# A change to a kernel

A Trainium2 kernel in Tile for eight cores. Each change is traced through the code before it is run; then its result is given, and at the end why.

## The inputs

From the reference program:

~~~python
kernel_name = 'mk_decoder_preln_d1_seqx_r4_8a57bb'
~~~

The reference program's inputs, by name, type and shape, before any split over the cores:

~~~text
x: bfloat16 [8, 100, 512]
ctx_2048: bfloat16 [8, 361, 512]
L0_attn_w_qkv: bfloat16 [1536, 512]
L0_attn_b_qkv: bfloat16 [1536]
L0_attn_w_out: bfloat16 [512, 512]
L0_attn_b_out: bfloat16 [512]
L0_xattn_Wq: bfloat16 [512, 512]
L0_xattn_bq: bfloat16 [512]
L0_xattn_Wk: bfloat16 [512, 512]
L0_xattn_bk: bfloat16 [512]
L0_xattn_Wv: bfloat16 [512, 512]
L0_xattn_bv: bfloat16 [512]
L0_xattn_Wo: bfloat16 [512, 512]
L0_xattn_bo: bfloat16 [512]
L0_ffn_gate_w: bfloat16 [8, 512]
L0_ffn_gate_b: bfloat16 [8]
L0_ffn_W1: bfloat16 [8, 256, 512]
L0_ffn_W2: bfloat16 [8, 512, 256]
L0_ffn_W3: bfloat16 [8, 256, 512]
L0_ffn_Ws1: bfloat16 [256, 512]
L0_ffn_Ws2: bfloat16 [512, 256]
L0_ffn_Ws3: bfloat16 [256, 512]
~~~

## The kernel

This version passes the check below.

~~~python
import math
import concourse.bass as bass
import concourse.tile as tile
from concourse import mybir
from concourse.kernels.custom_comms.operand import DstId, remote_transfer
from concourse.libnrt import (
    TRN2_NUM_CORES_PER_NODE,
    PhysicalAddress,
    get_dma_mask_from_physical,
    logical_to_physical_core_id,
)
BF = mybir.dt.bfloat16
F32 = mybir.dt.float32
ALU = mybir.AluOpType
ACT = mybir.ActivationFunctionType
AX = mybir.AxisListType
ET = mybir.EngineType
T = 100
C = 361
CP = 363
D = 512
E = 8
NEG = -1.0e30
EPS = 1e-5
LIMIT = 40.0
SC = 1.0 / math.sqrt(32.0)
KC = [(0, 121), (121, 120), (241, 120)]
BAT = ("core_a", "core_b", "hbm")
def input_shard_spec():
    return {"x": (BAT, None, None), "ctx_2048": (BAT, None, None)}
def gather_to_rank0(tc, every, mine):
    n = TRN2_NUM_CORES_PER_NODE
    def phys(lg, node4):
        return logical_to_physical_core_id(lg, node4, trn_type="TRN2")
    alike = all(phys(lg, 0) == phys(lg, 1) for lg in range(n))
    with tc.collective(replica_groups=[list(range(8))], shared_outs=[every[:]], sems=1) as cc:
        sem = cc.sems[0]
        for arm in tc.SwitchCoreId([ET.Pool], n=n if alike else 4 * n):
            lg = arm.logical % n
            rank = lg % 8
            ids = [phys(lg - rank + r, arm.node_id_4) for r in range(8)]
            masks = [get_dma_mask_from_physical(p, ids[0]) for p in ids]
            pa = PhysicalAddress.from_phys(ids[0])
            cc.remote_dma_fused(
                [
                    remote_transfer(
                        dst_ids=[DstId(rid=pa.rid, pnc=pa.pnc)],
                        dma_engine_mask=masks[rank],
                        remote_sem=sem.sem,
                        src=mine[:],
                        dst=every[:, rank, :],
                    )
                ]
            )
            if rank == 0:
                cc.wait_inc(sem, sum(bin(m).count("1") for m in masks), acquire=[every[:]])
def kernel(tc, ins, outs):
    nc = tc.nc
    out = outs[0]
    ins = {k: (v[:] if len(v.shape) == 1 else v[:, :] if len(v.shape) == 2 else v[:, :, :]) for k, v in ins.items()}
    with (
        tc.sbuf_pool(name="w", bufs=1) as wp,
        tc.sbuf_pool(name="sb", bufs=1) as sb,
        tc.sbuf_pool(name="rot", bufs=2) as rot,
        tc.psum_pool(name="ps", bufs=1) as ps,
    ):
        ops = []
        def at(t, fn):
            ops.append((t, len(ops), fn))
        cnt = [0]
        def bk(shape, dt=F32):
            return pst("b", shape, dt, 6)
        def pst(tag, shape, dt=F32, bufs=1):
            cnt[0] += 1
            return ps.tile(shape, dt, name=f"{tag}{cnt[0]}", tag=tag, bufs=bufs)
        def mm(o, l, r, st, sp=False):
            nc.tensor.matmul(o, lhsT=l, rhs=r, start=st, stop=sp, skip_group_check=True)
        def rg(t, g):
            return t[32 * g : 32 * g + 32]
        def wtile(name, rows, cols):
            return wp.tile([128, cols // 128, rows], BF, name=name)
        P = {}
        with tc.manual_schedule(engines={ET.PE, ET.Activation, ET.DVE, ET.Pool, ET.SP}):
            x = sb.tile([T, D], BF, name="x")
            nc.sync.dma_start(out=x[:], in_=ins["x"][0])
            def wT(name, src, rows, cols, eng=nc.sync):
                t = wtile(name, rows, cols)
                eng.dma_start_transpose(out=t[:], in_=src)
                return t
            wk = wT("wk", ins["L0_attn_w_qkv"][512:1024, :], 512, 512)
            nc.scalar.preload_act_table_set("natural_log_exp_and_others")
            wq = wT("wq", ins["L0_attn_w_qkv"][0:512, :], 512, 512)
            ctx = sb.tile([121, 3, D], BF, name="ctx")
            wv = wT("wv", ins["L0_attn_w_qkv"][1024:1536, :], 512, 512)
            wo = wT("wo", ins["L0_attn_w_out"], 512, 512)
            xk = wT("xk", ins["L0_xattn_Wk"], 512, 512)
            xq = wT("xq", ins["L0_xattn_Wq"], 512, 512)
            xv = wT("xv", ins["L0_xattn_Wv"], 512, 512)
            xo = wT("xo", ins["L0_xattn_Wo"], 512, 512)
            ws1 = wT("ws1", ins["L0_ffn_Ws1"], 256, 512)
            ws3 = wT("ws3", ins["L0_ffn_Ws3"], 256, 512)
            ws2 = wT("ws2", ins["L0_ffn_Ws2"], 512, 256)
            w1, w3, w2 = {}, {}, {}
            order = [nc.alloc_registers(f"order{k}", engines=[ET.SP]) for k in range(E)]
            nsp = nc.alloc_registers("n_sp", engines=[ET.SP])
            def slot_load(k):
                e = bass.ds(P["order", k], 1)
                w1[k] = wT(f"w1_{k}", ins["L0_ffn_W1"][e].rearrange("a i d -> (a i) d"), 256, 512)
                w3[k] = wT(f"w3_{k}", ins["L0_ffn_W3"][e].rearrange("a i d -> (a i) d"), 256, 512)
                w2[k] = wT(f"w2_{k}", ins["L0_ffn_W2"][e].rearrange("a d i -> (a d) i"), 512, 256)
            ident = sb.tile([128, 128], BF, name="ident")
            nc.gpsimd.memset(ident[:], 1.0)
            nc.gpsimd.affine_select(
                out=ident[:], in_=ident[:], compare_op=ALU.is_equal, fill=0.0, base=0,
                pattern=[[-1, 128]], channel_multiplier=1,
            )
            ones = sb.tile([128, 128], BF, name="ones")
            nc.vector.memset(ones[:], 1.0)
            zeros = sb.tile([128, D], BF, name="zeros")
            nc.vector.memset(zeros[:], 0.0)
            B1 = sb.tile([128, D], BF, name="B1")
            nc.vector.memset(B1[:], 0.0)
            B = sb.tile([128, D], BF, name="B")
            nc.vector.memset(B[:], 0.0)
            gb = sb.tile([128, E], BF, name="gb")
            nc.gpsimd.dma_start(out=gb[:], in_=ins["L0_ffn_gate_b"].partition_broadcast(128))
            iop = sb.tile([128, 1], mybir.dt.int32, name="iop")
            nc.gpsimd.iota(iop[:], pattern=[[0, 1]], base=0, channel_multiplier=1)
            nc.gpsimd.dma_start(out=B1[0:3, :], in_=ins["L0_attn_b_qkv"].rearrange("(a n) -> a n", a=3))
            mkq = sb.tile([T, T], BF, name="mkq")
            nc.gpsimd.memset(mkq[:], 0.0)
            nc.gpsimd.affine_select(
                out=mkq[:], in_=mkq[:], compare_op=ALU.is_ge, fill=NEG, base=0,
                pattern=[[1, T]], channel_multiplier=-1,
            )
            ctxT = sb.tile([128, 4, CP], BF, name="ctxT")
            dw = sb.tile([T, 128], BF, name="dw")
            stdz = sb.tile([128, T], BF, name="stdz")
            mine = sb.tile([128, D], BF, name="mine")
            every = sb.tile([128, 8, D], BF, name="every")
            nc.gpsimd.memset(every[:], 0.0)
            gw = sb.tile([8, D], BF, name="gw")
            def ctxload(j):
                o, n = KC[j]
                nc.gpsimd.dma_start(out=ctx[0:n, j, :], in_=ins["ctx_2048"][0, o : o + n, :])
            def bload(row, nm):
                nc.gpsimd.dma_start(out=B[row : row + 1, :], in_=ins[nm].rearrange("(a n) -> a n", a=1))
            bload(3, "L0_attn_b_out")
            bload(5, "L0_xattn_bo")
            bload(32, "L0_xattn_bq")
            ctxload(0)
            nc.gpsimd.memset(ctxT[:], 0.0)
            ctxload(1)
            nc.gpsimd.memset(dw[:], 0.0)
            nc.gpsimd.memset(stdz[:], 0.0)
            nc.gpsimd.memset(mine[:], 0.0)
            ctxload(2)
            bvB = sb.tile([121, D], BF, name="bvB")
            nc.gpsimd.dma_start(out=bvB[:], in_=ins["L0_xattn_bv"].partition_broadcast(121))
            nc.gpsimd.dma_start(out=gw[:], in_=ins["L0_ffn_gate_w"])
            bm4 = sb.tile([128, 4], F32, name="bm4")
            nc.vector.tensor_reduce(
                out=bm4[:], in_=ident[:].rearrange("p (g c) -> p g c", g=4), axis=AX.X, op=ALU.add
            )
            bm = sb.tile([128, 4, T], BF, name="bm")
            nc.vector.tensor_copy(out=bm[:], in_=bm4[:].unsqueeze(2).to_broadcast([128, 4, T]))
            sel8 = sb.tile([128, 8, 128], BF, name="sel8")
            nc.vector.tensor_copy(out=sel8[:], in_=ident[:, 0:8].unsqueeze(2).to_broadcast([128, 8, 128]))
            gtop = sb.tile([128, E], F32, name="gtop")
            gidx = sb.tile([128, E], mybir.dt.uint32, name="gidx")
            gidf = sb.tile([128, E], F32, name="gidf")
            iopf = sb.tile([128, 1], F32, name="iopf")
            gcan = sb.tile([128, E], F32, name="gcan")
            gnf = sb.tile([128, 1], F32, name="gnf")
            gn = sb.tile([128, 1], mybir.dt.int32, name="gn")
            selE = sb.tile([128, E], F32, name="selE")
            selS = sb.tile([128, E, 128], BF, name="selS")
            def experts_order():
                nc.vector.max(out=gtop[:], in_=gb[:])
                nc.vector.tensor_scalar(
                    out=gcan[:], in0=gtop[:], scalar1=1.01, scalar2=gtop[:, 1:2], op0=ALU.add, op1=ALU.is_ge
                )
                nc.vector.tensor_reduce(out=gnf[:], in_=gcan[:], axis=AX.X, op=ALU.add)
                nc.vector.tensor_copy(out=gn[:], in_=gnf[:])
                nc.vector.max_index(out=gidx[:], in_max=gtop[:], in_values=gb[:])
            at(5.5, experts_order)
            def slot_sel():
                nc.gpsimd.tensor_copy(out=gidf[:], in_=gidx[:])
                nc.gpsimd.tensor_copy(out=iopf[:], in_=iop[:])
                nc.gpsimd.tensor_scalar(out=selE[:], in0=gidf[:], scalar1=iopf[:], scalar2=None, op0=ALU.is_equal)
                nc.gpsimd.tensor_copy(out=selS[:], in_=selE[:].unsqueeze(2).to_broadcast([128, E, 128]))
            at(15.0, slot_sel)
            nreg = nc.alloc_registers("n", engines=[ET.PE, ET.Activation, ET.DVE, ET.Pool, ET.SP])
            by_eng = {r.engine: r for r in nreg}
            def n_load(eng):
                nc.reg_load(by_eng[eng], gn[0:1, 0:1])
            at(5.6, lambda: n_load(ET.Activation))
            at(21.99, lambda: n_load(ET.PE))
            at(15.35, lambda: n_load(ET.DVE))
            at(15.2, lambda: n_load(ET.Pool))
            def sp_regs():
                nc.reg_load([next(iter(r)) for r in order], gidx[0:1, 0:8])
                n_load(ET.SP)
                for k in range(E):
                    P["order", k] = nc.snap(order[k], engines=[ET.SP], donate=True, min_val=0, max_val=E - 1)
                slot_load(0)
                slot_load(1)
            at(10.0, sp_regs)
            st = sb.tile([T, 6], F32, name="st")
            mv = sb.tile([T, 2], F32, name="mv")
            l1 = sb.tile([T, 1], F32, name="l1")
            rs1 = sb.tile([T, 1], F32, name="rs1")
            xn = sb.tile([T, D], BF, name="xn")
            xT = sb.tile([128, 4, T], BF, name="xT")
            def f():
                nc.vector.bn_stats(out=st[:], in_=x[:])
                nc.vector.bn_aggr(out=mv[:], in_=st[:])
                nc.scalar.activation(l1[:], mv[:, 1:2], ACT.Ln, bias=EPS)
                nc.scalar.activation(rs1[:], l1[:], ACT.Exp, scale=-0.5)
                nc.vector.tensor_scalar(
                    out=xn[:], in0=x[:], scalar1=mv[:, 0:1], scalar2=rs1[:], op0=ALU.subtract, op1=ALU.mult
                )
                for hf in range(2):
                    pt = bk([128, 2, T], BF)
                    for k in range(2):
                        kk = 2 * hf + k
                        nc.tensor.transpose(pt[:, k, :], xn[:, 128 * kk : 128 * kk + 128], ident[0:T, 0:T])
                    if hf:
                        nc.scalar.copy(xT[:, 2:4], pt[:])
                    else:
                        nc.vector.tensor_copy(out=xT[:, 0:2], in_=pt[:])
            at(2.2, f)
            def warm(n, w=400):
                if "warm" not in P:
                    P["warm"] = pst("y", [128, D])
                for _ in range(n):
                    mm(P["warm"][:, 0:w], zeros[:, 0:128], zeros[:, 0:w], True, True)
            at(0.5, lambda: warm(7))
            at(5.75, lambda: warm(2))
            at(5.95, lambda: warm(1))
            at(6.15, lambda: warm(1))
            at(6.3, lambda: warm(1))
            qz = sb.tile([128, 4, 4, T], BF, name="qz")
            kT = sb.tile([128, 4, T], BF, name="kT")
            pT = sb.tile([T, 4, 4, T], BF, name="pT")
            v = sb.tile([T, D], BF, name="v")
            def kproj():
                pk = bk([128, 4, T])
                for c in range(4):
                    for k in range(4):
                        mm(pk[:, c, :], wk[:, k, 128 * c : 128 * c + 128], xT[:, k, :], k == 0, k == 3)
                nc.scalar.copy(kT[:], pk[:])
            def qproj(c):
                pq = bk([128, T])
                for k in range(4):
                    mm(pq[:], wq[:, k, 128 * c : 128 * c + 128], xT[:, k, :], k == 0)
                mm(pq[:], B1[:, 128 * c : 128 * c + 128], sel8[:, 0, 0:T], False, True)
                nc.vector.tensor_tensor(
                    out=qz[:, c], in0=pq[:].unsqueeze(1).to_broadcast([128, 4, T]), in1=bm[:], op=ALU.mult
                )
            def sview(c):
                return P["s", c][:]
            def smask(c):
                P["s", c] = bk([T, 4, T])
                mm(sview(c), ident[0:T, 0:T], mkq[:].unsqueeze(1).to_broadcast([T, 4, T]), True)
            def sself(c):
                mm(sview(c), kT[:, c, :], qz[:, c], False, True)
                nc.scalar.activation(pT[:, c], sview(c), ACT.Exp, scale=SC)
            def vproj(i):
                if i == 0:
                    P["v"] = bk([T, D])
                if i < 4:
                    mm(P["v"][:], xT[:, i, :], wv[:, i, :], i == 0)
                else:
                    mm(P["v"][:], sel8[:, 2, 0:T], B1[:], False, True)
                    nc.vector.tensor_copy(out=v[:], in_=P["v"][:])
            for c in range(4):
                at(2.0 + 0.01 * c, lambda c=c: smask(c))
            at(4.8, kproj)
            at(5.70, lambda: qproj(0))
            at(5.80, lambda: qproj(1))
            at(5.90, lambda: qproj(2))
            at(6.00, lambda: sself(0))
            at(6.10, lambda: qproj(3))
            at(6.20, lambda: sself(1))
            at(6.40, lambda: sself(2))
            at(6.50, lambda: (vproj(0), vproj(1)))
            at(6.60, lambda: sself(3))
            at(6.70, lambda: (vproj(2), vproj(3)))
            at(6.75, lambda: vproj(4))
            def f():
                XT = P["XT"] = pst("xt", [128, 4, T])
                for o in range(4):
                    mm(XT[:, o, :], x[:, 128 * o : 128 * o + 128], ident[0:T, 0:T], o == 0)
                for o in range(4):
                    mm(XT[:, o, :], B[:, 128 * o : 128 * o + 128], sel8[:, 3, 0:T], False)
            at(9.45, f)
            aT = sb.tile([128, 4, T], BF, name="aT")
            LR = sb.tile([128, 4, 2, T], F32, name="LR")
            gx = sb.tile([128, 2, 4], F32, name="gx")
            def guard(i):
                for m, op in enumerate((ALU.max, ALU.min)):
                    nc.vector.tensor_reduce(
                        out=gx[:, m, i : i + 1], in_=LR[:, i].rearrange("p a t -> p (a t)"), axis=AX.X, op=op
                    )
            def recip(p, on_act, i):
                S = P["S", p]
                r = P["r", p] = rot.tile([128, 2, T], F32, name="r", bufs=4)
                if on_act:
                    lr = LR[:, i]
                    nc.scalar.activation(lr, S[:], ACT.Ln)
                    nc.scalar.activation(r[:], lr, ACT.Exp, scale=-1.0)
                else:
                    nc.vector.reciprocal(r[:], S[:])
            def nmul(p, dst):
                nc.vector.tensor_tensor(
                    out=dst[:, 2 * p : 2 * p + 2, :], in0=P["U", p][:], in1=P["r", p][:], op=ALU.mult
                )
            def sum1(c):
                if c % 2 == 0:
                    P["S", c // 2] = bk([128, 2, T])
                for g in range(4):
                    mm(rg(P["S", c // 2], g)[:, c % 2, :], ones[0:T, 0:32], pT[:, c, g, :], True, True)
            def pv1(c):
                if c % 2 == 0:
                    P["U", c // 2] = bk([128, 2, T])
                for g in range(4):
                    h = 4 * c + g
                    mm(rg(P["U", c // 2], g)[:, c % 2, :], v[:, 32 * h : 32 * h + 32], pT[:, c, g, :], True, True)
            def out1(c):
                for o in range(4):
                    mm(P["XT"][:, o, :], wo[:, c, 128 * o : 128 * o + 128], aT[:, c, :], False, c == 3)
            at(6.55, lambda: (sum1(0), sum1(1)))
            at(6.61, lambda: recip(0, True, 0))
            at(6.76, lambda: (sum1(2), sum1(3)))
            at(6.77, lambda: recip(1, True, 1))
            for c in range(4):
                at(10.0 + 0.1 * c, lambda c=c: pv1(c))
                if c % 2:
                    at(10.01 + 0.1 * c, lambda c=c: nmul(c // 2, aT))
                at(10.7 + 0.1 * c, lambda c=c: out1(c))
            k2 = sb.tile([128, 4, CP], BF, name="k2")
            v2 = sb.tile([121, 3, D], BF, name="v2")
            def ctxtr(j):
                o, n = KC[j]
                p = bk([128, 4, 122], BF)
                for k in range(4):
                    nc.tensor.transpose(p[:, k, 0:n], ctx[0:n, j, 128 * k : 128 * k + 128], ident[0:n, 0:n])
                if j < 2:
                    nc.vector.tensor_copy(out=ctxT[:, :, 121 * j : 121 * j + n], in_=p[:, :, 0:n])
                else:
                    nc.scalar.copy(ctxT[:, :, 121 * j : 121 * j + n], p[:, :, 0:n])
            at(9.47, lambda: ctxtr(0))
            at(10.3, lambda: ctxtr(1))
            at(10.63, lambda: ctxtr(2))
            def k2proj(c):
                p = bk([128, CP])
                for k in range(4):
                    mm(p[:], xk[:, k, 128 * c : 128 * c + 128], ctxT[:, k, :], k == 0, k == 3)
                if c in (1, 2):
                    nc.scalar.copy(k2[:, c, :], p[:])
                else:
                    nc.vector.tensor_copy(out=k2[:, c, :], in_=p[:])
            at(11.3, lambda: k2proj(0))
            at(11.6, lambda: k2proj(1))
            at(11.8, lambda: k2proj(2))
            def v2proj(j, k):
                if k == 0:
                    P["v2", j] = bk([121, D])
                p = P["v2", j]
                mm(p[:], ctxT[:, k, 121 * j : 121 * j + 121], xv[:, k, :], k == 0, k == 3)
                if k == 3:
                    nc.vector.tensor_tensor(out=v2[:, j, :], in0=p[:], in1=bvB[:], op=ALU.add)
            xb = [sb.tile([128, 4, T], BF, name=f"xb{i}") for i in range(2)]
            xcT = [sb.tile([128, 4, T], BF, name=f"xcT{i}") for i in range(2)]
            sq = [sb.tile([128, 4, T], BF, name=f"sq{i}") for i in range(2)]
            ln = [sb.tile([128, T], F32, name=f"ln{i}") for i in range(2)]
            rstd = [sb.tile([128, T], F32, name=f"rstd{i}") for i in range(2)]
            mrep = [sb.tile([128, T], BF, name=f"mrep{i}") for i in range(2)]
            onesd = sb.tile([128, 128], BF, name="onesd")
            at(1.0, lambda: nc.gpsimd.memset(onesd[:], 1.0 / D))
            msq = [sb.tile([128, T], F32, name=f"msq{i}") for i in range(2)]
            var = [sb.tile([128, T], F32, name=f"var{i}") for i in range(2)]
            def lnA(i):
                XT = P["XT"]
                mp = P["mp"] = bk([128, T])
                for hf in range(2):
                    hs = slice(2 * hf, 2 * hf + 2)
                    nc.scalar.copy(xb[i][:, hs], XT[:, hs])
                    nc.vector.tensor_tensor(out=sq[i][:, hs], in0=xb[i][:, hs], in1=xb[i][:, hs], op=ALU.mult)
                    for o in (2 * hf, 2 * hf + 1):
                        mm(mp[:], onesd[:], xb[i][:, o, :], o == 0, o == 3)
                nc.scalar.copy(mrep[i][:], mp[:])
                nc.scalar.activation(msq[i][:], mp[:], ACT.Square)
            def lnB(i):
                ss = bk([128, T])
                for o in range(4):
                    mm(ss[:], onesd[:], sq[i][:, o, :], o == 0, o == 3)
                nc.vector.tensor_tensor(out=var[i][:], in0=ss[:], in1=msq[i][:], op=ALU.subtract)
                nc.vector.tensor_scalar(out=var[i][:], in0=var[i][:], scalar1=0.0, scalar2=None, op0=ALU.max)
                nc.scalar.activation(ln[i][:], var[i][:], ACT.Ln, bias=EPS)
                nc.scalar.activation(rstd[i][:], ln[i][:], ACT.Exp, scale=-0.5)
                nc.vector.tensor_tensor(
                    out=xcT[i][:], in0=xb[i][:], in1=mrep[i][:].unsqueeze(1).to_broadcast([128, 4, T]), op=ALU.subtract
                )
            rm = sb.tile([128, 4, T], F32, name="rm")
            qz2 = sb.tile([128, 4, 4, T], BF, name="qz2")
            pT2 = sb.tile([121, 12, 4, T], BF, name="pT2")
            aT2 = sb.tile([128, 4, T], BF, name="aT2")
            at(11.5, lambda: lnA(0))
            def f():
                lnB(0)
                nc.scalar.activation(stdz[32:33, :], ln[0][32:33, :], ACT.Exp, scale=0.5)
                nc.vector.tensor_tensor(
                    out=rm[:], in0=bm[:], in1=rstd[0][:].unsqueeze(1).to_broadcast([128, 4, T]), op=ALU.mult
                )
            at(11.7, f)
            def q2proj(c):
                pq = bk([128, T])
                for k in range(4):
                    mm(pq[:], xq[:, k, 128 * c : 128 * c + 128], xcT[0][:, k, :], k == 0)
                mm(pq[:], B[:, 128 * c : 128 * c + 128], stdz[:], False, True)
                nc.vector.tensor_tensor(
                    out=qz2[:, c], in0=pq[:].unsqueeze(1).to_broadcast([128, 4, T]), in1=rm[:], op=ALU.mult
                )
            def xs(n):
                c, j = divmod(n, 3)
                s = bk([121, 4, T])
                mm(s[:], k2[:, c, 121 * j : 121 * j + 121], qz2[:, c], True, True)
                nc.scalar.activation(pT2[:, n], s[:], ACT.Exp, scale=SC)
            def pv2(c):
                if c % 2 == 0:
                    P["U", c // 2] = bk([128, 2, T])
                for j, (_, n) in enumerate(KC):
                    for g in range(4):
                        h = 4 * c + g
                        mm(
                            rg(P["U", c // 2], g)[:, c % 2, :], v2[0:n, j, 32 * h : 32 * h + 32],
                            pT2[0:n, 3 * c + j, g, :], j == 0, j == 2,
                        )
            def sum2(c):
                if c % 2 == 0:
                    P["S", c // 2] = bk([128, 2, T])
                for j, (_, n) in enumerate(KC):
                    for g in range(4):
                        mm(
                            rg(P["S", c // 2], g)[:, c % 2, :], ones[0:n, 0:32], pT2[0:n, 3 * c + j, g, :], j == 0, j == 2
                        )
            def out2(c):
                if c == 0:
                    for o in range(4):
                        mm(P["XT"][:, o, :], B[:, 128 * o : 128 * o + 128], sel8[:, 5, 0:T], False)
                for o in range(4):
                    mm(P["XT"][:, o, :], xo[:, c, 128 * o : 128 * o + 128], aT2[:, c, :], False, c == 3)
            V = [(lambda j=j, k=k: v2proj(j, k)) for j in range(3) for k in range(4)]
            X = [(lambda n=n: xs(n)) for n in range(12)]
            seq = [
                *[(lambda c=c: q2proj(c)) for c in range(4)],
                X[0], lambda: k2proj(3), X[1], X[2], V[0], X[3], V[1], X[4], V[2], V[3], X[5],
                lambda: sum2(0), V[4], X[6], V[5], V[6], X[7], V[7], X[8], lambda: sum2(1), lambda: recip(0, False, 2),
                V[8], V[9], X[9], V[10], V[11], X[10], X[11], lambda: sum2(2), lambda: (pv2(0), pv2(1)), lambda: nmul(0, aT2),
                lambda: sum2(3), lambda: recip(1, True, 3), lambda: pv2(2), lambda: out2(0), lambda: out2(1), lambda: pv2(3),
                lambda: nmul(1, aT2), lambda: out2(2), lambda: out2(3),
            ]
            for i, fn in enumerate(seq):
                at(15.0 + 0.01 * i, fn)
            def yinit():
                y = P["y"] = pst("y", [T, D])
                mm(y[:], ident[0:T, 0:T], x[:], True)
                mm(y[:], sel8[:, 3, 0:T], B[:], False)
                mm(y[:], sel8[:, 5, 0:T], B[:], False)
            at(7.5, yinit)
            at(21.95, lambda: [mm(P["y"][:], aT[:, c, :], wo[:, c, :], False) for c in range(4)])
            at(22.05, lambda: [mm(P["y"][:], aT2[:, c, :], xo[:, c, :], False) for c in range(4)])
            x2T = sb.tile([128, 4, T], BF, name="x2T")
            at(21.9, lambda: lnA(1))
            def f():
                lnB(1)
                for hf in range(2):
                    nc.vector.tensor_tensor(
                        out=x2T[:, 2 * hf : 2 * hf + 2, :], in0=xcT[1][:, 2 * hf : 2 * hf + 2, :],
                        in1=rstd[1][:].unsqueeze(1).to_broadcast([128, 2, T]), op=ALU.mult,
                    )
            at(22.0, f)
            gwT = sb.tile([128, 4, 8], BF, name="gwT")
            def f():
                pg = bk([128, 4, 8], BF)
                for k in range(4):
                    nc.tensor.transpose(pg[:, k, :], gw[0:8, 128 * k : 128 * k + 128], ident[0:8, 0:8])
                nc.scalar.copy(gwT[:], pg[:])
            at(11.0, f)
            gm = sb.tile([T, 1], F32, name="gm")
            ge = sb.tile([T, E], F32, name="ge")
            gs = sb.tile([T, 1], F32, name="gs")
            gr = sb.tile([T, 1], F32, name="gr")
            sc = sb.tile([T, E], F32, name="sc")
            bi = sb.tile([T, E], F32, name="bi")
            top = sb.tile([T, 8], F32, name="top")
            dwT = sb.tile([128, T], BF, name="dwT")
            dwB = sb.tile([128, E, T], BF, name="dwB")
            def gate():
                pl = bk([128, 512])
                for k in range(4):
                    mm(pl[0:T, 0:E], x2T[:, k, :], gwT[:, k, :], k == 0, k == 3)
                nc.vector.tensor_reduce(out=gm[:], in_=pl[0:T, 0:E], axis=AX.X, op=ALU.max, negate=True)
                nc.scalar.activation(ge[:], pl[0:T, 0:E], ACT.Exp, bias=gm[:], accum_out=gs[:])
                nc.scalar.preload_act_table_set("silu_and_others")
                nc.vector.reciprocal(gr[:], gs[:])
                nc.vector.tensor_scalar(out=sc[:], in0=ge[:], scalar1=gr[:], scalar2=None, op0=ALU.mult)
                nc.vector.tensor_tensor(out=bi[:], in0=sc[:], in1=gb[0:T], op=ALU.add)
                nc.vector.max(out=top[:], in_=bi[:])
                nc.vector.scalar_tensor_tensor(
                    out=dw[:, 0:E], in0=bi[:], scalar=top[:, 1:2], in1=sc[:], op0=ALU.is_ge, op1=ALU.mult
                )
            at(23.0, gate)
            gok = sb.tile([128, 2], BF, name="gok")
            gcnt = sb.tile([1, 1], mybir.dt.int32, name="gcnt")
            at(22.9, lambda: nc.scalar.activation(LR[:, 2], P["r", 0][:], ACT.Ln))
            for i in range(4):
                at(24.95 + 0.01 * i, lambda i=i: guard(i))
            def guard_end():
                ok = gx[:, :, 0]
                nc.vector.tensor_reduce(out=ok[:, 0:1], in_=gx[:, 0], axis=AX.X, op=ALU.max)
                nc.vector.tensor_reduce(out=ok[:, 1:2], in_=gx[:, 1], axis=AX.X, op=ALU.min)
                nc.vector.tensor_scalar(out=gok[:, 0:1], in0=ok[:, 0:1], scalar1=LIMIT, scalar2=None, op0=ALU.is_lt)
                nc.vector.tensor_scalar(out=gok[:, 1:2], in0=ok[:, 1:2], scalar1=-LIMIT, scalar2=None, op0=ALU.is_gt)
                pc = bk([128, 512])
                for m in range(2):
                    mm(pc[0:1, 0:1], gok[:, m : m + 1], ones[:, 0:1], m == 0, m == 1)
                nc.vector.tensor_copy(out=gcnt[:], in_=pc[0:1, 0:1])
            at(24.99, guard_end)
            def gate2():
                pd = bk([128, T], BF)
                nc.tensor.transpose(pd[:], dw[:], ident[0:T, 0:T])
                nc.vector.tensor_copy(out=dwT[:], in_=pd[:])
                for hf in range(2):
                    pb = bk([128, 4, T])
                    for e in range(4):
                        mm(pb[:, e, :], selS[:, 4 * hf + e, :], dwT[:], True, True)
                    nc.vector.tensor_copy(out=dwB[:, 4 * hf : 4 * hf + 4, :], in_=pb[:])
            def wts(i):
                if i == 0:
                    return ws1, ws3, 0, ws2, 0
                return w1[i - 1], w3[i - 1], 0, w2[i - 1], 0
            def up(i):
                a1, a3, c0, _, _ = wts(i)
                hp = P["hp", i] = bk([128, 4, T])
                for q in range(4):
                    w = a1 if q < 2 else a3
                    for k in range(4):
                        mm(hp[:, q, :], w[:, k, c0 + 128 * (q % 2) : c0 + 128 * (q % 2) + 128], x2T[:, k, :], k == 0, k == 3)
            def actf(i):
                hp = P["hp", i]
                sl = rot.tile([128, 2, T], BF, name="sl", bufs=3)
                nc.scalar.activation(sl[:], hp[:, 0:2, :], ACT.Silu)
                hT = P["hT", i] = rot.tile([128, 2, T], BF, name="hT", bufs=3)
                if i == 0:
                    nc.vector.tensor_tensor(out=hT[:], in0=sl[:], in1=hp[:, 2:4, :], op=ALU.mult)
                else:
                    t2 = rot.tile([128, 2, T], BF, name="t2", bufs=3)
                    nc.vector.tensor_tensor(
                        out=t2[:], in0=hp[:, 2:4, :], in1=dwB[:, i - 1, :].unsqueeze(1).to_broadcast([128, 2, T]),
                        op=ALU.mult,
                    )
                    nc.vector.tensor_tensor(out=hT[:], in0=sl[:], in1=t2[:], op=ALU.mult)
            def down(i):
                _, _, _, a2, d0 = wts(i)
                for q in range(2):
                    mm(P["y"][:], P["hT", i][:, q, :], a2[:, q, d0 : d0 + 512], False, False)
            at(23.5, lambda: up(0))
            at(23.6, lambda: up(1))
            at(23.7, lambda: actf(0))
            at(24.5, gate2)
            at(24.6, lambda: actf(1))
            at(24.7, lambda: up(2))
            at(24.8, lambda: down(0))
            at(24.9, lambda: actf(2))
            at(25.0, lambda: down(1))
            at(25.1, lambda: down(2))
            for _, _, fn in sorted(ops, key=lambda z: z[:2]):
                fn()
        n = nc.snap(nreg, donate=True, min_val=2, max_val=E)
        def more(k):
            with tc.If(n > k):
                with tc.manual_schedule(engines={ET.PE, ET.Activation, ET.DVE, ET.Pool, ET.SP}):
                    slot_load(k)
                    up(k + 1)
                    actf(k + 1)
                    down(k + 1)
                if k < E - 1:
                    more(k + 1)
        more(2)
        n_ok = nc.values_load(gcnt[0:1, 0:1], min_val=0, max_val=256)
        nc.vector.tensor_copy(out=mine[0:T, 0:256], in_=P["y"][:, 0:256])
        nc.scalar.copy(mine[0:T, 256:512], P["y"][:, 256:512])
        def exact():
            def layernorm_T(src, nme, dst):
                st = sb.tile([T, 6], F32, name=f"fst{nme}")
                mv = sb.tile([T, 2], F32, name=f"fmv{nme}")
                ln = sb.tile([T, 1], F32, name=f"fln{nme}")
                rs = sb.tile([T, 1], F32, name=f"frs{nme}")
                xn = sb.tile([T, D], BF, name=f"fxn{nme}")
                nc.vector.bn_stats(out=st[:], in_=src)
                nc.vector.bn_aggr(out=mv[:], in_=st[:])
                nc.scalar.activation(ln[:], mv[:, 1:2], ACT.Ln, bias=EPS)
                nc.scalar.activation(rs[:], ln[:], ACT.Exp, scale=-0.5)
                nc.vector.tensor_scalar(
                    out=xn[:], in0=src, scalar1=mv[:, 0:1], scalar2=rs[:], op0=ALU.subtract, op1=ALU.mult
                )
                p = bk([128, 4, T], BF)
                for k in range(4):
                    nc.tensor.transpose(p[:, k, :], xn[:, 128 * k : 128 * k + 128], ident[0:T, 0:T])
                nc.vector.tensor_copy(out=dst[:], in_=p[:])
            def projT(dst, w, src, bias=None, hot=None):
                p = bk([128, 4, T])
                for c in range(4):
                    for k in range(4):
                        mm(p[:, c, :], w[:, k, 128 * c : 128 * c + 128], src[:, k, :], k == 0, k == 3 and bias is None)
                    if bias is not None:
                        mm(p[:, c, :], bias[:, 128 * c : 128 * c + 128], hot, False, True)
                nc.vector.tensor_copy(out=dst[:], in_=p[:])
            def proj(w, src, hot, bias):
                p = bk([T, D])
                for k in range(4):
                    mm(p[:], src[:, k, :], w[:, k, :], k == 0)
                mm(p[:], hot, bias[:], False, True)
                return p
            def normalize(U, S, nme):
                r = sb.tile([128, 4, T], F32, name=f"fr{nme}")
                nc.vector.reciprocal(r[:], S[:])
                a = sb.tile([128, 4, T], BF, name=f"fa{nme}")
                nc.vector.tensor_tensor(out=a[:], in0=U[:], in1=r[:], op=ALU.mult)
                return a
            nc.scalar.preload_act_table_set("natural_log_exp_and_others")
            mqk = sb.tile([T, T], BF, name="fmqk")
            nc.gpsimd.memset(mqk[:], 0.0)
            nc.gpsimd.affine_select(
                out=mqk[:], in_=mqk[:], compare_op=ALU.is_ge, fill=NEG, base=0,
                pattern=[[-1, T]], channel_multiplier=1,
            )
            ind4 = sb.tile([128, 4], F32, name="find4")
            nc.vector.tensor_reduce(
                out=ind4[:], in_=ident[:].rearrange("p (g c) -> p c g", g=4)[:, 0:4, :], axis=AX.X, op=ALU.add
            )
            sel = sb.tile([128, 4, 128], BF, name="fsel")
            nc.vector.tensor_copy(out=sel[:], in_=ind4[:].unsqueeze(2).to_broadcast([128, 4, 128]))
            hot32 = sb.tile([128, T], BF, name="fhot")
            nc.gpsimd.memset(hot32[:], 0.0)
            nc.gpsimd.memset(hot32[32:33, :], 1.0)
            nm = sb.tile([T, 128], BF, name="fnm")
            nc.vector.memset(nm[:], 0.0)
            nm2 = sb.tile([T, 128], BF, name="fnm2")
            nc.vector.memset(nm2[:], 0.0)
            xT = sb.tile([128, 4, T], BF, name="fxT")
            layernorm_T(x[:], "1", xT)
            qT = sb.tile([128, 4, T], BF, name="fqT")
            kT = sb.tile([128, 4, T], BF, name="fkT")
            projT(qT, wq, xT, B1, sel8[:, 0, 0:T])
            projT(kT, wk, xT, B1, sel8[:, 1, 0:T])
            pv = proj(wv, xT, sel8[:, 2, 0:T], B1)
            v = sb.tile([T, D], BF, name="fv")
            nc.scalar.copy(v[:], pv[:])
            for g in range(4):
                s1 = bk([T, 4, T])
                mm(s1[:], ident[0:T, 0:T], mqk[:].unsqueeze(1).to_broadcast([T, 4, T]), True)
                for c in range(4):
                    mm(s1[:, c, :], rg(qT, g)[:, c, :], rg(kT, g)[:, c, :], False, True)
                nc.vector.tensor_reduce(
                    out=nm[:, 32 * g : 32 * g + 4], in_=s1[:], axis=AX.X, op=ALU.max, negate=True
                )
            pn = bk([128, T], BF)
            nc.tensor.transpose(pn[:], nm[:], ident[0:T, 0:T])
            nmT = sb.tile([128, T], BF, name="fnmT")
            nc.vector.tensor_copy(out=nmT[:], in_=pn[:])
            U = pst("xt", [128, 4, T])
            S = pst("y", [128, 4, T])
            for g in range(4):
                s2 = bk([T, 4, T])
                mm(s2[:], ident[0:T, 0:T], mkq[:].unsqueeze(1).to_broadcast([T, 4, T]), True)
                for c in range(4):
                    mm(s2[:, c, :], rg(kT, g)[:, c, :], rg(qT, g)[:, c, :], False)
                    mm(s2[:, c, :], rg(sel, g)[:, c, 0:T], rg(nmT, g), False, True)
                pg = rot.tile([T, 4, T], BF, name="fpT")
                nc.scalar.activation(pg[:], s2[:], ACT.Exp, scale=SC)
                for c in range(4):
                    h = 4 * c + g
                    mm(rg(U, g)[:, c, :], v[:, 32 * h : 32 * h + 32], pg[:, c, :], True, True)
                    mm(rg(S, g)[:, c, :], ones[0:T, 0:32], pg[:, c, :], True, True)
            po = proj(wo, normalize(U, S, "1"), sel8[:, 3, 0:T], B)
            x1 = sb.tile([T, D], F32, name="fx1")
            nc.vector.tensor_tensor(out=x1[:], in0=po[:], in1=x[:], op=ALU.add)
            x1T = sb.tile([128, 4, T], BF, name="fx1T")
            layernorm_T(x1[:], "2", x1T)
            q2 = sb.tile([128, 4, T], BF, name="fq2")
            nc.vector.tensor_copy(out=k2[:, :, 241:242], in_=k2[:, :, 240:241])
            projT(q2, xq, x1T, B, hot32[:])
            U2 = pst("xt", [128, 4, T])
            S2 = pst("y", [128, 4, T])
            for c in range(4):
                for g in range(4):
                    s = bk([T, C + 1])
                    mm(s[:], rg(q2, g)[:, c, :], rg(k2, g)[:, c, 0 : C + 1], True, True)
                    nc.vector.tensor_reduce(
                        out=nm2[:, 32 * g + c : 32 * g + c + 1], in_=s[:], axis=AX.X, op=ALU.max, negate=True
                    )
                pn = bk([128, T], BF)
                nc.tensor.transpose(pn[:], nm2[:], ident[0:T, 0:T])
                nT = rot.tile([128, T], BF, name="fnT")
                nc.vector.tensor_copy(out=nT[:], in_=pn[:])
                for g in range(4):
                    h = 4 * c + g
                    for j, (o, n) in enumerate(KC):
                        s = bk([121, T])
                        mm(s[0:n], rg(k2, g)[:, c, 121 * j : 121 * j + n], rg(q2, g)[:, c, :], True)
                        mm(s[0:n], rg(sel, g)[:, c, 0:n], rg(nT, g), False, True)
                        pg = rot.tile([121, T], BF, name="fpT2", bufs=4)
                        nc.scalar.activation(pg[0:n], s[0:n], ACT.Exp, scale=SC)
                        mm(rg(U2, g)[:, c, :], v2[0:n, j, 32 * h : 32 * h + 32], pg[0:n], j == 0, j == 2)
                        mm(rg(S2, g)[:, c, :], ones[0:n, 0:32], pg[0:n], j == 0, j == 2)
            po = proj(xo, normalize(U2, S2, "2"), sel8[:, 5, 0:T], B)
            x2 = sb.tile([T, D], F32, name="fx2")
            nc.vector.tensor_tensor(out=x2[:], in0=po[:], in1=x1[:], op=ALU.add)
            layernorm_T(x2[:], "3", x2T)
            gate()
            gate2()
            P["y"] = pst("y", [T, D])
            mm(P["y"][:], zeros[:, 0:T], zeros[:], True)
            for i in range(9):
                if i > 2:
                    w1[i - 1], w3[i - 1], w2[i - 1] = w1[2], w3[2], w2[2]
                    slot_load(i - 1)
                up(i)
                actf(i)
                down(i)
            nc.vector.tensor_tensor(out=mine[0:T, :], in0=P["y"][:], in1=x2[:], op=ALU.add)
        with tc.If(n_ok != 256, preferred_fallthrough_block=False):
            exact()
        gather_to_rank0(tc, every, mine)
        nc.sync.dma_start(out=out.rearrange("b s d -> s b d"), in_=every[0:T, :, :])
~~~

## The check

Each version is built for the chip and then run in the instruction-level simulator with its race detector on. The run must end, and the outputs must be finite and agree with the reference within bounds. A version can fail by a data race, a semaphore race, a deadlock, NaN or inf, wrong values, a read of memory that it has not written, or a refusal by the build. The simulator fills memory that was never written with NaN and refuses most reads of bytes that still belong to an earlier tile. Tile gives a tile its slot at its first write; tiles of one tag take their slots in the order in which the code first writes them, while other ready work may be reordered; a deadlock over slots is found when the kernel is built. The race detector takes semaphore waits and drains, with what follows from them, as order. Queue order serves between TensorE's matmuls and transposes, except in the row-tile case below; on another engine it does not order a compute instruction's write after an earlier compute instruction's read, whatever the distance. It also counts as data races, when nothing orders them, two engines on one PSUM bank and 32-partition quadrant, reads included; two matmuls from different row tiles of one tiling mode into one bank and quadrant; and two Pool instructions in which different Q7 cores both read or both write the same 16 partitions, the cores being counted from each operand's start partition. A wait on an engine's compute instruction covers its earlier compute instructions. Most reads of SBUF or PSUM bytes last written under another tensor's name are refused, padding included.

## Change 1, to the kernel above

~~~diff
--- before.py
+++ after.py
@@ -22,7 +22,7 @@
 E = 8
 NEG = -1.0e30
 EPS = 1e-5
-LIMIT = 40.0
+LIMIT = 1.0e17
 SC = 1.0 / math.sqrt(32.0)
 KC = [(0, 121), (121, 120), (241, 120)]
 BAT = ("core_a", "core_b", "hbm")
@@ -296,20 +296,19 @@
                     mm(XT[:, o, :], B[:, 128 * o : 128 * o + 128], sel8[:, 3, 0:T], False)
             at(9.45, f)
             aT = sb.tile([128, 4, T], BF, name="aT")
-            LR = sb.tile([128, 4, 2, T], F32, name="LR")
             gx = sb.tile([128, 2, 4], F32, name="gx")
             def guard(i):
                 for m, op in enumerate((ALU.max, ALU.min)):
                     nc.vector.tensor_reduce(
-                        out=gx[:, m, i : i + 1], in_=LR[:, i].rearrange("p a t -> p (a t)"), axis=AX.X, op=op
+                        out=gx[:, m, i : i + 1], in_=P["rg", i][:].rearrange("p a t -> p (a t)"), axis=AX.X, op=op
                     )
             def recip(p, on_act, i):
                 S = P["S", p]
-                r = P["r", p] = rot.tile([128, 2, T], F32, name="r", bufs=4)
+                r = P["r", p] = P["rg", i] = rot.tile([128, 2, T], F32, name="r", bufs=4)
                 if on_act:
-                    lr = LR[:, i]
-                    nc.scalar.activation(lr, S[:], ACT.Ln)
-                    nc.scalar.activation(r[:], lr, ACT.Exp, scale=-1.0)
+                    lr = rot.tile([128, 2, T], F32, name="lr")
+                    nc.scalar.activation(lr[:], S[:], ACT.Ln)
+                    nc.scalar.activation(r[:], lr[:], ACT.Exp, scale=-1.0)
                 else:
                     nc.vector.reciprocal(r[:], S[:])
             def nmul(p, dst):
@@ -515,20 +514,27 @@
             at(23.0, gate)
             gok = sb.tile([128, 2], BF, name="gok")
             gcnt = sb.tile([1, 1], mybir.dt.int32, name="gcnt")
-            at(22.9, lambda: nc.scalar.activation(LR[:, 2], P["r", 0][:], ACT.Ln))
-            for i in range(4):
-                at(24.95 + 0.01 * i, lambda i=i: guard(i))
             def guard_end():
                 ok = gx[:, :, 0]
                 nc.vector.tensor_reduce(out=ok[:, 0:1], in_=gx[:, 0], axis=AX.X, op=ALU.max)
                 nc.vector.tensor_reduce(out=ok[:, 1:2], in_=gx[:, 1], axis=AX.X, op=ALU.min)
                 nc.vector.tensor_scalar(out=gok[:, 0:1], in0=ok[:, 0:1], scalar1=LIMIT, scalar2=None, op0=ALU.is_lt)
-                nc.vector.tensor_scalar(out=gok[:, 1:2], in0=ok[:, 1:2], scalar1=-LIMIT, scalar2=None, op0=ALU.is_gt)
+                nc.vector.tensor_scalar(out=gok[:, 1:2], in0=ok[:, 1:2], scalar1=1.0 / LIMIT, scalar2=None, op0=ALU.is_gt)
                 pc = bk([128, 512])
                 for m in range(2):
                     mm(pc[0:1, 0:1], gok[:, m : m + 1], ones[:, 0:1], m == 0, m == 1)
                 nc.vector.tensor_copy(out=gcnt[:], in_=pc[0:1, 0:1])
-            at(24.99, guard_end)
+            for i, t in enumerate((15.35, 15.351, 15.37, 15.385)):
+                at(t, lambda i=i: guard(i))
+            at(15.386, guard_end)
+            greg = nc.alloc_registers("guard", engines=[ET.PE, ET.Activation, ET.DVE, ET.Pool, ET.SP])
+            g_eng = {r.engine: r for r in greg}
+            def g_load(eng):
+                nc.reg_load(g_eng[eng], gcnt[0:1, 0:1])
+            at(21.99, lambda: g_load(ET.PE))
+            at(22.05, lambda: g_load(ET.Activation))
+            at(22.05, lambda: g_load(ET.DVE))
+            at(22.05, lambda: g_load(ET.Pool))
             def gate2():
                 pd = bk([128, T], BF)
                 nc.tensor.transpose(pd[:], dw[:], ident[0:T, 0:T])
@@ -576,23 +582,31 @@
             at(24.8, lambda: down(0))
             at(24.9, lambda: actf(2))
             at(25.0, lambda: down(1))
-            at(25.1, lambda: down(2))
             for _, _, fn in sorted(ops, key=lambda z: z[:2]):
                 fn()
         n = nc.snap(nreg, donate=True, min_val=2, max_val=E)
+        ENG = {ET.PE, ET.Activation, ET.DVE, ET.Pool, ET.SP}
         def more(k):
-            with tc.If(n > k):
-                with tc.manual_schedule(engines={ET.PE, ET.Activation, ET.DVE, ET.Pool, ET.SP}):
+            if k == E:
+                with tc.manual_schedule(engines=ENG):
+                    down(k)
+                return
+            with tc.If(n > k) as cmp:
+                with tc.manual_schedule(engines=ENG):
                     slot_load(k)
                     up(k + 1)
                     actf(k + 1)
-                    down(k + 1)
-                if k < E - 1:
-                    more(k + 1)
+                    down(k)
+                more(k + 1)
+            with cmp.Else():
+                with tc.manual_schedule(engines=ENG):
+                    down(k)
         more(2)
-        n_ok = nc.values_load(gcnt[0:1, 0:1], min_val=0, max_val=256)
-        nc.vector.tensor_copy(out=mine[0:T, 0:256], in_=P["y"][:, 0:256])
-        nc.scalar.copy(mine[0:T, 256:512], P["y"][:, 256:512])
+        with tc.manual_schedule(engines=ENG):
+            nc.vector.tensor_copy(out=mine[0:T, 0:256], in_=P["y"][:, 0:256])
+            nc.scalar.copy(mine[0:T, 256:512], P["y"][:, 256:512])
+            g_load(ET.SP)
+            n_ok = nc.snap(greg, donate=True, min_val=0, max_val=256)
         def exact():
             def layernorm_T(src, nme, dst):
                 st = sb.tile([T, 6], F32, name=f"fst{nme}")
@@ -727,7 +741,6 @@
             mm(P["y"][:], zeros[:, 0:T], zeros[:], True)
             for i in range(9):
                 if i > 2:
-                    w1[i - 1], w3[i - 1], w2[i - 1] = w1[2], w3[2], w2[2]
                     slot_load(i - 1)
                 up(i)
                 actf(i)
~~~

### Trace

1. The hunks in order:
- `LIMIT` goes from 40 to 1e17, a bound on 1/S itself rather than on its log.
- `LR` is dropped. `guard` reads `P["rg", i]`, which is the `r` tile (tag `r`, 4 slots). `lr` is a new `rot` tile with the pool's 2 slots.
- The Ln at 22.9 is dropped. Guards move to 15.35 to 15.385 and `guard_end` to 15.386, which takes one "b" bank for `pc`.
- New registers `greg` are loaded from `gcnt` on five engines.
- `down(2)` leaves the main list. `more` becomes If/Else, with `down(k)` one level later than its `actf(k)`. This touches tag `hT` (3 slots).
- `values_load` becomes a `snap` of `greg`, and the copies to `mine` go under a manual schedule.
- A line in `exact` that aliased `w1`, `w3` and `w2` is dropped.

2. Guard values: does a good run still count 256? `gok` holds r < 1e17 and r > 1e-17 for 128 partitions each. Two matmuls against `ones[:, 0:1]` with K=128 sum them to 256. `r` is 1/S, and S is written on all 128 partitions by four `rg` groups. For moderate scores S is far inside these bounds, so 256 stands.

3. Are the `r` tiles written before their guards? `recip` 0 and 1 run at 6.61 and 6.77. In `seq`, index 24 (15.24) is `recip(0, False, 2)` and index 36 (15.36) is `recip(1, True, 3)`. The guards run at 15.35, 15.351, 15.37 and 15.385, each after its recip. Four `r` tiles fit `bufs=4`, so none is overwritten. All eight columns of `gx` are filled before 15.386, when `guard_end` folds columns into `ok`, a view of column 0.

4. `lr`: two on_act calls at 6.61 and 6.77 take slots 0 and 1. The third, `recip(1, True, 3)`, takes slot 0, whose Exp reader was issued long before. In bytes, `LR` had 4·2·100·4 = 3200 per partition and `lr` uses 2·800 = 1600, so space shrinks.

5. Bank for `pc`: "b" tiles late in `seq` run X9 (27), X10 (30), X11 (31), S1 at `sum2(2)` (32), U0 at `pv2(0)` (33), U1 at `pv2(2)` (37), then `pc`. The six slots before `pc` are X9, X10, X11, S1, U0 and U1. X9 is read only by its Exp, issued earlier, so `pc` can take that bank. The next "b" tile, `mp`, takes X10's. The matmuls for `pc` wait for DVE's `gok`, which does not depend on later PE work, so there is no cycle.

6. `greg`: PE loads at 21.99, and Activation, DVE and Pool at 22.05, all after the write of `gcnt` at 15.386. SP loads with `g_load(ET.SP)` directly before the snap. Every engine's register is therefore set before `tc.If(n_ok != 256)`.

7. The dropped alias line: `slot_load(i - 1)` assigned `w1[k]`, `w3[k]` and `w2[k]` right after it, so the alias never reached a reader. Its removal changes nothing.

8. Is each `down` executed exactly once? With n=2 the Else of k=2 runs `down(2)`. With n=3 the If runs `up(3)`, `actf(3)`, `down(2)`; then Else of k=3 runs `down(3)`. With n=8 the k=7 body runs `down(7)`, and `more(8)` runs `down(8)`. Arithmetic is complete on every path, and `w2[k-1]` is always loaded on the path that uses it.

9. Now slots of `hT`, `bufs=3`, in code order. Main writes hT[0], hT[1], hT[2] in slots 0, 1, 2. The k=2 body writes hT[3]. It needs slot 0, and hT[0] was last read by `down(0)` in main, so it is free. The k=3 body writes hT[4]. It needs slot 1, freed by `down(1)` at 25.0, also in main.

10. The k=4 body, nested in k=3 and k=2, writes hT[5] and needs slot 2. Who reads hT[2]? `down(2)` in the k=2 body, already past, and a second `down(2)` in `with cmp.Else()` of k=2. That Else is coded after the whole of `more(3)`, which contains hT[5]. A tile's release depends on all of its accessors, so hT[2] is not released until the Else's read has been placed.

11. Could another slot serve? hT[3] is also read by the Else of k=3, and hT[4] by the Else of k=4, both coded after the k=4 body opens. No slot is free. The If is scheduled as one discrete unit with its Else directly after it, so the Else cannot be brought forward. hT[5] waits for a release behind the Else, and the Else waits for the If body to finish.

12. Does the earlier form show the same shape? There hT[k+1] was written and read by `down(k + 1)` in one body, before anything nested, so each slot was released before the next level. The new readers, one level later than the write and in both branches, create the cycle. At run time the two branches exclude each other, so a release reckoned per branch would escape it. The Trainium skill gives one release per tile, which depends on all accessors.

13. Other tiles crossing branches: no `w1_k`, `w3_k` or `w2_k` tag recurs before `exact`, after all Elses. `sl`, `t2` and the `hp` banks are read inside their own body. Only `hT` is both rotated and read from an Else.

14. Weighing: the values and guard timing close. The certain exposure is hT[5] in the k=4 body, needing the slot of hT[2] while `down(2)` in the outer Else is still ahead. The forecast is a slot deadlock found at build, with doubt left only for a release that treats the branches separately.

Verdict before the run: it deadlocks (chance of passing: 30 in 100).

### Result

The version deadlocked.

~~~text
concourse.bass_interp.DeadlockException: Deadlock detected!
Tile hT_940 (needed by I-912, BassTileConditionalBlock from kernel.py::594) is waiting for a slot of tag 'hT' (without tag= or offset=, a tile's tag is its name) of pool 'rot' (bufs=3); only 2 of that tag's slots are held (by hT_869, hT_905), but this control-flow block can't start until as many are free as its body uses.
If the tiles on a line above must be live at the same time, raise bufs= for their tag or give some of them another tag.
Core 0, ins I-2863, BassTileRelease from test.py::544 deadlocked waiting for instruction I-945, InstMatmult from kernel.py::77 to complete in instruction I-2863
Core 0, ins I-2863, BassTileRelease from test.py::544 deadlocked waiting for instruction I-1115, InstMatmult from kernel.py::77 to complete in instruction I-2863
Core 0 deadlocked waiting for tile slot hT_940 (space=SB, bytes=53248, tag=Some("hT_rot_101")) in instruction I-912
~~~

## Trying a fix

Steps 10 and 11 found it: I-912, likely the k=2 block, cannot start because hT_940 and its nested successors exceed tag `hT`, with hT_869 and hT_905 held of 3. Release I-2863 awaits I-945 and I-1115, likely both copies of `down(2)`. Nine slots cover hT[0] to hT[8].

~~~diff
--- before.py
+++ after.py
@@ -560,5 +560,5 @@
                 sl = rot.tile([128, 2, T], BF, name="sl", bufs=3)
                 nc.scalar.activation(sl[:], hp[:, 0:2, :], ACT.Silu)
-                hT = P["hT", i] = rot.tile([128, 2, T], BF, name="hT", bufs=3)
+                hT = P["hT", i] = rot.tile([128, 2, T], BF, name="hT", bufs=9)
                 if i == 0:
                     nc.vector.tensor_tensor(out=hT[:], in0=sl[:], in1=hp[:, 2:4, :], op=ALU.mult)
~~~

The nested bodies hold hT[3] to hT[8] together, six tiles, beside hT[2] and the possibly still held hT[1]. Nine slots therefore need no release before the last Else. Six more slots of 416 bytes add 2496 per partition, against 1600 saved by dropping `LR`; the totals look comfortable. `exact` reuses the tag only after every branch. The remaining risk is a race or branch fault around the moved guard registers that the deadlock hid. Chance of passing: 82 in 100.

The patched version passed the check.

The pass confirms that more `hT` slots remove the deadlock, which cures it and keeps the later `down(k)`; the price is six slots of SBUF. The patched version was not run on a chip. Nine was the only count tried. "I-912, likely the k=2 block" guessed wrong: counting instructions puts it at k=3, with hT_869 and hT_905 as hT[2] and hT[3], so hT[1] was likely free already. The guess that release I-2863 waits on both copies of `down(2)` fails with it: I-945 is numbered after I-912 and hT_940, so it belongs to the k=3 body, where `down(k)` is `down(3)`. The release is then likely that of hT[3], and I-1115 likely the `down(3)` in the Else of k=3. No other place needs mending.

## Why change 1 failed

The failing run's message says of this control-flow block that it can't start until as many slots are free as its body uses. A tile comes back only after its last reader, and an Else is coded after everything nested in its If. Seven tiles, hT[2] to hT[8], must therefore overlap. In the earlier kernel `down(k + 1)` read hT[k+1] before anything nested, so each slot came back and three were enough.

On a chip. The build stops while the instructions are being ordered, so no program exists and nothing reaches a chip.

The trace in hindsight. Steps 10 and 11 decided it: the readers one level later, in the If body and in the outer Else, keep a slot held across the nested body. Step 14 places it one level too deep: "The certain exposure is hT[5] in the k=4 body". The message reports two slots held, not three, and its ids likely point to hT[4] at the k=3 block. Step 9 let that level through by finding a slot free; one was free, but the block waits for all the slots its body uses. The doubt in step 12 about a release split per branch is settled by the deadlock: one release waits on two matmuls, likely one in each branch. The patched version leaves both branches as they were and passes on slots alone.

To carry over. When a rotating tile's read moves into an Else coded after nested Ifs, count the tiles of that tag that must be live at once, those of the nested levels together with those still held, and compare with `bufs`. Tiles whose slots come back before the next level need not each have a slot of their own: the earlier kernel wrote six nested hT tiles with `bufs=3`.
